# A change to a kernel

A Trainium2 kernel in raw Bass. Each change is traced through the code before it is run; then its result is given, and at the end why.

## The inputs

The reference program's inputs, by name, type and shape:

~~~text
x: float32 [6250, 256]
src: int32 [106250]
dst: int32 [106250]
node_type_24: int32 [6250]
L0_gnn_emb: float32 [24, 256]
L0_gnn_le_W1: float32 [1024, 512]
L0_gnn_le_b1: float32 [1024]
L0_gnn_ln_g: float32 [1024]
L0_gnn_ln_b: float32 [1024]
L0_gnn_le_W2: float32 [256, 1024]
L0_gnn_le_b2: float32 [256]
L0_gnn_W1: float32 [256, 256]
L0_gnn_al1: float32 [4, 64]
L0_gnn_ar1: float32 [4, 64]
L0_gnn_b1: float32 [256]
L0_gnn_W2: float32 [256, 256]
L0_gnn_al2: float32 [4, 64]
L0_gnn_ar2: float32 [4, 64]
L0_gnn_b2: float32 [256]
L0_ffn_W_fx: float32 [256, 512]
L0_ffn_b_fx: float32 [512]
L0_ffn_W_x: float32 [256, 512]
L0_ffn_b_x: float32 [512]
L0_ffn_W_slice: float32 [64, 64]
L0_ffn_b_slice: float32 [64]
L0_ffn_W_q: float32 [64, 64]
L0_ffn_W_k: float32 [64, 64]
L0_ffn_W_v: float32 [64, 64]
L0_ffn_W_out: float32 [512, 256]
L0_ffn_b_out: float32 [256]
L0_ffn_temperature: float32 [1, 8, 1, 1]
~~~

## The kernel

This version passes the check below. Parts that the changes do not touch are left out, as marked.

~~~python
from contextlib import ExitStack
import concourse.bass as bass
from concourse import mybir
ALU = mybir.AluOpType
ACT = mybir.ActivationFunctionType
AX = mybir.AxisListType
F32 = mybir.dt.float32
BF16 = mybir.dt.bfloat16
I32 = mybir.dt.int32
DVE_ONLY = (mybir.EngineType.DVE,)
ACT_ONLY = (mybir.EngineType.Activation,)
P = 128
# ... lines 13 to 15 left out
FF = 1024
NT = -(-N // P)
# ... lines 18 to 34 left out
class Core:
    def __init__(self, nc, ctx, dram):
        self.nc, self.ctx, self.d = nc, ctx, dram
    def sem(self, name):
        return self.ctx.enter_context(self.nc.semaphore(name))
    def sb(self, name, shape, dt=F32):
        return self.ctx.enter_context(self.nc.sbuf_tensor(name, shape, dt))
def sems(nc, ctx, *names):
    return [ctx.enter_context(nc.semaphore(n)) for n in names]
def over_tiles(eng, body):
    body(0, 0)
    with eng.Fori(0, (NT - 1) // 2) as k:
# ... lines 47 to 50 left out
def constants_and_weights(c):
    nc, d = c.nc, c.d
    with ExitStack() as ctx:
        def sb(name, shape, dt=F32):
            return ctx.enter_context(nc.sbuf_tensor(name, shape, dt))
# ... lines 56 to 93 left out
        with nc.Block() as block:
            @block.sync
            def _(sp):
                def load(dst, src):
                    sp.dma_start(dst, src).then_inc(loaded, 16)
                    n_loaded[0] += 16
                with nc.allow_non_contiguous_dma(reason="short vectors"):
# ... lines 101 to 109 left out
                    load(c.ln_g[:], d["ln_g"].rearrange("(k p) -> p k", p=P))
                    load(c.ln_b[:], d["ln_b"].rearrange("(k p) -> p k", p=P))
# ... lines 112 to 256 left out
                              start=k == 0, stop=k == 1)
                done(m)
                for i in range(2):
                    for k in range(2):
                        for o in range(2):
                            m = M(pm[2 + i][:, 8 * k:8 * k + 8], gw[i][:, o, k * P:(k + 1) * P], attn[i][:, o, :],
                                  start=o == 0, stop=o == 1)
                    done(m)
                pe.wait_ge(v_step, 57)
                for k in range(8):
                    if k >= 2:
                        pe.wait_ge(v_step, 59 + k - 2)
                    for cc in range(2):
                        m = M(pm[4 + k % 2][:, 0:ROW], le2[:, cc, k * P:(k + 1) * P], gext1[:, cc, :],
                              start=cc == 0, stop=cc == 1)
                    done(m)
                for cc in range(2):
                    m = M(pm[6][:, 0:ROW], le2_bw[:, cc, :], gext1[:, cc, :], start=cc == 0, stop=cc == 1)
                done(m)
                for k in range(2):
                    for h in range(SH):
                        m = M(pm[k][:, h * SG:(h + 1) * SG], wxT[:, h, k * P:(k + 1) * P], wsl[:], start=True, stop=True)
                    done(m)
                for h in range(SH):
                    m = M(pm[7][:, h * SG:(h + 1) * SG], bx_w[:, h, :], wsl[:], start=True, stop=True)
                done(m)
                M(pm[2][:], one_row[:], base_f[0:1, 0:512], start=True, stop=True)
                m = M(pm[3][:, 0:ET - 512], one_row[:], base_f[0:1, 512:ET], start=True, stop=True)
                done(m)
                for g in range(7):
                    rows = min(P, ET - g * P)
                    pe.wait_ge(v_step, 73 if g < 2 else 75 + 2 * (g - 2))
                    q = pm[4 + g % 2]
                    T(q[:, 0:rows], src_f[0:rows, g, :], c.ident[0:rows, 0:rows])
                    m = T(q[:, 256:256 + rows], rel_f[0:rows, g, :], c.ident[0:rows, 0:rows])
                    done(m)
def encode(c):
    nc, d = c.nc, c.d
    with ExitStack() as ctx:
        def sb(name, shape, dt=F32):
            return ctx.enter_context(nc.sbuf_tensor(name, shape, dt))
        x = [sb(f"x{i}", [P, D]) for i in range(2)]
        lab = [sb(f"lab{i}", [96, P], I32) for i in range(2)]
        hot = [sb(f"hot{i}", [96, P], BF16) for i in range(2)]
        xn = [sb(f"xn{i}", [P, D]) for i in range(2)]
        xnT = [sb(f"xnT{i}", [P, D]) for i in range(2)]
        zn = [sb(f"zn{i}", [P, FF]) for i in range(2)]
        yT = [sb(f"yT{i}", [P, FF]) for i in range(2)]
        fe = [sb(f"fe{i}", [P, ROW]) for i in range(2)]
        st = [sb(f"st{i}", [P, 32]) for i in range(2)]
        junk = sb("junk", [P, ET])
        tile_f = [sb(f"tile_f{i}", [P, 1]) for i in range(2)]
        tile_i = [sb(f"tile_i{i}", [P, 1], I32) for i in range(2)]
        rows = [sb(f"rows{i}", [P, P], I32) for i in range(2)]
        cnt = [sb(f"cnt{i}", [P, 1]) for i in range(2)]
        start_f = [sb(f"start_f{i}", [P, 1]) for i in range(2)]
        start_i = [sb(f"start_i{i}", [P, 1], I32) for i in range(2)]
        p_xT = ctx.enter_context(nc.psum_tensor("p_xT", [P, 512], F32))
        p_z = [ctx.enter_context(nc.psum_tensor(f"p_z{i}", [P, 2, 512], F32)) for i in range(2)]
        p_zT = ctx.enter_context(nc.psum_tensor("p_zT", [P, 2, 512], F32))
        p_fe = ctx.enter_context(nc.psum_tensor("p_fe", [P, 512], F32))
        in_ = sems(nc, ctx, "x_in0", "x_in1")
        stored = sems(nc, ctx, "fe_stored0", "fe_stored1")
        scattered = sems(nc, ctx, "er_scattered0", "er_scattered1")
        found = sems(nc, ctx, "rows_in0", "rows_in1")
        (chain, xn_ready, hot_ready, z_half, xT_done, xT_ready, z_done, var_x, std_x, var_z, std_z, scale_z, zn_ready,
         zT_done, yT_ready, fe_done, fe_ready, tile_ready, start_ready) = sems(
            nc, ctx, "chain", "xn_ready", "hot_ready", "z_half", "xT_done", "xT_ready", "z_done", "var_x", "std_x",
            "var_z", "std_z", "scale_z", "zn_ready", "zT_done", "yT_ready", "fe_done", "fe_ready", "tile_ready",
            "start_ready")
        free_x, counted = sems(nc, ctx, "free_x", "counted")
        with nc.Block() as block:
            @block.sync
            def _(sp):
                def store(j, q):
                    sp.wait_ge(fe_ready, j + 1)
                    sp.dma_start(d["table1"][bass.ds(j * P, P), :], fe[q][:]).then_inc(stored[q], 16)
                def load(j, q, n=P):
                    sp.wait_ge(free_x, j + 1)
                    sp.dma_start(x[q][0:n, :], d["x"][bass.ds(j * P, n), :]).then_inc(in_[q], 16)
                    at = d["labels"]
                    sp.dma_start(lab[q][:], at[bass.ds(j * P, P)].unsqueeze(0).broadcast_to([96, P])).then_inc(in_[q], 16)
                sp.sem_inc(free_x, 2)
                load(0, 0)
                load(1, 1)
                with sp.Fori(0, (NT - 3) // 2) as k:
                    load(2 * k + 2, 0)
                    store(2 * k, 0)
                    load(2 * k + 3, 1)
                    store(2 * k + 1, 1)
                load(NT - 1, 0, TAIL)
                for j in range(NT - 3, NT):
                    store(j, j % 2)
                for q in range(2):
                    sp.wait_ge(stored[q], 16 * len(range(q, NT, 2)))
            @block.gpsimd
            def _(pool):
                def fetch(j, q):
                    pool.wait_ge(tile_ready, j + 1)
                    pool.nop(nofuse=True)
                    nc.gpsimd.indirect_dma_start(
                        out=rows[q][:], out_offset=None, in_=d["dst"],
                        in_offset=bass.IndirectOffsetOnAxis(ap=tile_i[q][:], axis=0)).then_inc(found[q], 16)
                def scatter(j, q, n=P):
                    pool.wait_ge(fe_ready, j + 1)
                    pool.wait_ge(start_ready, j + 1)
                    pool.nop(nofuse=True)
                    nc.gpsimd.indirect_dma_start(
# ... lines 365 to 382 stand in the diff
                    V.tensor_scalar(hot[q][:], lab[q][:], c.klass[0:96, :], None, ALU.is_equal).then_inc(hot_ready, 1)
                    dve.wait_ge(chain, 4 * j + 1)
                    dve.nop(nofuse=True)
                    V.bn_aggr(s[:, 6:8], s[:, 0:6]).then_inc(var_x, 1)
                    V.tensor_scalar(junk[:], c.base_bc[:], c.nid[:, bass.ds(j, 1)], 0.0, ALU.is_lt, ALU.add,
                                    accum_out=tile_f[q][:]).then_inc(chain, 1)
                    dve.wait_ge(chain, 4 * j + 2)
# ... lines 390 to 395 stand in the diff
                    V.tensor_scalar(xn[q][:], x[q][:], s[:, 6:7], s[:, 9:10], ALU.subtract,
                                    ALU.mult).then_inc(xn_ready, 1)
                    dve.wait_ge(xn_ready, j + 1)
                    dve.sem_inc(free_x, 1)
                def norm_z(j, q):
                    s = st[q]
                    dve.wait_ge(z_done, j + 1)
                    V.bn_stats(s[:, 10:16], p_z[q][:, 0, :])
                    V.bn_stats(s[:, 16:22], p_z[q][:, 1, :]).then_inc(z_half, 1)
                    dve.wait_ge(z_half, 2 * j + 1)
                    dve.nop(nofuse=True)
                    V.bn_aggr(s[:, 22:24], s[:, 10:22]).then_inc(var_z, 1)
                    dve.wait_ge(std_z, j + 1)
                    V.reciprocal(s[:, 25:26], s[:, 24:25]).then_inc(z_half, 1)
                    dve.wait_ge(z_half, 2 * j + 2)
                    V.scalar_tensor_tensor(out=s[:, 26:27], in0=s[:, 22:23], scalar=-1.0, in1=s[:, 25:26],
                                           op0=ALU.mult, op1=ALU.mult).then_inc(scale_z, 1)
                    dve.wait_ge(scale_z, j + 1)
                    V.tensor_scalar(zn[q][:, 0:512], p_z[q][:, 0, :], s[:, 25:26], s[:, 26:27], ALU.mult,
                                    ALU.add).then_inc(zn_ready, 1)
                def edge_start(j, q):
                    if not (isinstance(j, int) and j < 2):
                        dve.wait_ge(scattered[q], (j - q) * 8)
                    dve.wait_ge(found[q], 16 * (j // 2 + 1) if isinstance(j, int) else (j + 2 - q) * 8)
                    V.tensor_scalar(junk[:, 0:P], rows[q][:], c.nid[:, bass.ds(j, 1)], 0.0, ALU.is_lt, ALU.add,
                                    accum_out=cnt[q][:]).then_inc(counted, 1)
                    dve.wait_ge(counted, 2 * j + 1)
                    V.scalar_tensor_tensor(out=start_f[q][:], in0=tile_f[q][:], scalar=float(P), in1=cnt[q][:],
                                           op0=ALU.mult, op1=ALU.add).then_inc(counted, 1)
                    dve.wait_ge(counted, 2 * j + 2)
                    V.tensor_copy(start_i[q][:], start_f[q][:]).then_inc(start_ready, 1)
                    V.tensor_copy(c.start[:, bass.ds(j, 1)], start_f[q][:])
                def features(j, q):
                    if not (isinstance(j, int) and j < 2):
                        dve.wait_ge(stored[q], (j - q) * 8)
# ... lines 431 to 460 stand in the diff
                    s = st[q]
                    act.wait_ge(var_z, j + 1)
                    A(s[:, 24:25], s[:, 23:24], ACT.Sqrt, bias=c.eps[:]).then_inc(std_z, 1)
# ... lines 464 to 486 stand in the diff
                M, T = nc.tensor.matmul, nc.tensor.transpose
                def xT(j, q):
                    pe.wait_ge(xn_ready, j + 1)
                    for k in range(2):
                        t = T(p_xT[:, k * P:(k + 1) * P], xn[q][:, k * P:(k + 1) * P], c.ident[:])
                    t.then_inc(xT_done, 1)
                def z(j, q):
                    pe.wait_ge(xT_ready, j + 1)
                    pe.wait_ge(hot_ready, j + 1)
                    for h in range(2):
                        cols = slice(h * 512, (h + 1) * 512)
                        for k in range(2):
                            M(p_z[q][:, h, :], xnT[q][:, k * P:(k + 1) * P], c.w1a[:, k, cols], start=k == 0, stop=False)
                        m = M(p_z[q][:, h, :], hot[q][:], c.label_rows[:, cols], start=False, stop=True)
                    m.then_inc(z_done, 1)
                def zT(j, q):
                    pe.wait_ge(zn_ready, 2 * j + 2)
                    for h in range(2):
                        for i in range(4):
                            k = 4 * h + i
                            t = T(p_zT[:, h, i * P:(i + 1) * P], zn[q][:, k * P:(k + 1) * P], c.ident[:])
                        t.then_inc(zT_done, 1)
                def fe_mm(j, q):
                    pe.wait_ge(yT_ready, 2 * j + 2)
                    if not (isinstance(j, int) and j == 0):
                        pe.wait_ge(fe_ready, j)
# ... lines 513 to 531 stand in the diff
        def sb(name, shape, dt=F32):
            return ctx.enter_context(nc.sbuf_tensor(f"{name}_{layer}", shape, dt))
        def two(name, shape, dt=F32):
            return [sb(f"{name}{i}", shape, dt) for i in range(2)]
        rows = two("rows", [P, TPB, ROW])
        scaled = sb("scaled", [P, RING, D])
        window = sb("window", [P, RING, P])
        idx_now = two("idx_now", [P, TPB], I32)
        er = two("er_now", [BP, P])
        el = sb("el", [P, BP])
        dst_i = two("dst_i", [BP, P + 2], I32)
        cut = sb("cut", [BP, P + 1])
        fst = sb("fst", [BP, P])
        e0 = sb("e0", [BP, P])
        e = sb("e", [BP, P])
        run_max = sb("run_max", [BP, P])
        node_max = sb("node_max", [BP, P])
        full_max = sb("full_max", [BP, P])
        down = sb("down", [BP, P])
        prob = sb("prob", [BP, P])
        last_max = sb("last_max", [BP, TPB])
        carried = sb("carried", [HEADS, NB * TPB + 1])
        brought = sb("brought", [HEADS, TPB])
        spread_junk = sb("spread_junk", [BP, TPB])
        carry = sb("carry", [BP, 1])
        fade = sb("fade", [BP, 1])
        fade_t = sb("fade_t", [BP, TPB])
        wt = two("wt", [P, BP])
        fades = two("fades", [P, 3, TPB])
        kept = sb("kept", [P, 2, 3])
        er_at = sb("er_at", [P, EPP, HEADS])
        spread = sb("spread", [P, HEADS, EPP])
        first_id = sb("first_id", [P, 1], I32)
        first_row = sb("first_row", [P, ROW])
        first = sb("first", [P, RING, 3])
        p_part = [ctx.enter_context(nc.psum_tensor(f"p_part{i}_{layer}", [P, 512], F32)) for i in range(RING)]
        p_e = ctx.enter_context(nc.psum_tensor(f"p_e_{layer}", [P, 512], F32))
        p_carry = ctx.enter_context(nc.psum_tensor(f"p_carry_{layer}", [P, 512], F32))
        p_w = ctx.enter_context(nc.psum_tensor(f"p_w_{layer}", [P, 512], F32))
        p_fade = ctx.enter_context(nc.psum_tensor(f"p_fade_{layer}", [P, 512], F32))
        names = ["idx_ready", "el_ready", "eT_done", "link", "last_ready", "last_done", "brought_ready",
                 "brought_done", "down_ready", "carry_ready", "exp_done", "fade_done", "fade_ready", "w_done",
                 "fadeT_done", "w_ready", "scaled_ready", "mm_done", "kept_ready", "taken", "fixed",
                 "copied", "psum_zero"]
        S = dict(zip(names, sems(nc, ctx, *(f"{n}_{layer}" for n in names))))
        moved, row_in, scanned = sems(nc, ctx, *(f"{n}_{layer}" for n in ("er_moved", "row_in", "scanned")))
        gathered = sems(nc, ctx, *(f"gathered{i}_{layer}" for i in range(2)))
        loaded = sems(nc, ctx, *(f"batch_in{i}_{layer}" for i in range(2)))
        PREP = TPB - 23
        ZEROED = RING + (2 if layer == 1 else 1)
        LEAD = RING - 1
        def ring(q, s):
            return (q * TPB + s) % RING
        with nc.Block() as block:
            @block.sync
            def _(sp):
                def load(b, q):
                    sp.wait_ge(S["down_ready"], b + 1)
                    ee, dd = d[f"er_edge{layer}"], d["dst_seq"]
                    sp.dma_start(er[q][:], ee.rearrange("h (b t e) -> b t h e", t=TPB, e=P)[bass.ds(b, 1)].rearrange(
                        "b t h e -> (b t) h e")).then_inc(loaded[q], 16)
                    sp.dma_start(dst_i[q][:], d["dst_over"][bass.ds(b * TPB, TPB), :].unsqueeze(1).broadcast_to(
                        [TPB, HEADS, P + 2])).then_inc(loaded[q], 16)
                at = d["dst_seq"]
                with nc.allow_non_contiguous_dma(reason="one id per partition"):
                    sp.dma_start(first_id[:], bass.AP(at.tensor, at.offset + 1, [[EPP, P], [1, 1]])).then_inc(moved, 16)
                sp.wait_ge(moved, 16)
                sp.dma_start(er_at[:], d[f"er_start{layer}"].rearrange("(p a) h -> p a h", p=P)).then_inc(moved, 16)
                for h in range(HEADS):
                    sp.wait_ge(scanned, h + 1)
                    sp.dma_start(d[f"er_edge{layer}"][h].rearrange("(p a) -> p a", p=P), spread[:, h, :]).then_inc(moved, 16)
                sp.wait_ge(moved, 16 * (2 + HEADS))
                sp.sem_inc(S["down_ready"], 2)
                with sp.Fori(0, PAIRS) as k:
                    load(2 * k, 0)
                    load(2 * k + 1, 1)
            @block.gpsimd
            def _(pool):
                pool.wait_ge(moved, 16)
                nc.gpsimd.indirect_dma_start(
                    out=first_row[:], out_offset=None, in_=d[f"table{layer}"],
                    in_offset=bass.IndirectOffsetOnAxis(ap=first_id[:], axis=0)).then_inc(row_in, 16)
                with pool.Fori(0, PAIRS) as k:
# ... lines 615 to 626 left out
            def _(dve):
# ... lines 628 to 688 left out
                def scale(q, s):
# ... lines 690 to 707 left out
                def batch(b, q, ahead, more=False):
                    steps = prep(b + 1, 1 - q) if ahead else {}
# ... lines 710 to 712 left out
                    for s in range(TPB):
# ... lines 714 to 719 left out
                        scales = ahead or s + LEAD < TPB
# ... lines 721 to 725 left out
                        if scales:
                            if s == TPB - LEAD:
                                dve.wait_ge(S["w_ready"], 2 * b + 4)
                            scale(*to)
# ... lines 730 to 749 left out
                for s in range(LEAD):
                    make_window(s, 0, s)
                    scale(0, s)
                with dve.Fori(0, PAIRS - 1) as k:
# ... lines 754 to 758 left out
            def _(act):
                A = nc.scalar.activation
                def prep(b, q):
                    def pick():
                        act.wait_ge(gathered[q], (b + 2 - q) * 8 * TPB)
                        A(el[:].rearrange("p (t h) -> p t h", h=HEADS), rows[q][:, :, D:D + HEADS],
                          ACT.Copy).then_inc(S["el_ready"], 1)
                    def probs():
                        act.wait_ge(S["down_ready"], b + 3)
                        A(prob[:], down[:], ACT.Exp).then_inc(S["exp_done"], 1)
                        A(fade[:], full_max[:, 0:1], ACT.Exp, bias=carry[:], scale=-1.0).then_inc(S["fade_done"], 1)
                    def copy_out():
                        act.wait_ge(S["w_done"], b + 1)
                        A(wt[q][:], p_w[:, 0:BP], ACT.Copy).then_inc(S["w_ready"], 1)
                        act.wait_ge(S["fadeT_done"], b + 1)
                        A(fades[q][:].rearrange("p a t -> p (a t)"), p_fade[:, 0:3 * TPB],
                          ACT.Copy).then_inc(S["w_ready"], 1)
                    return {PREP: pick, PREP + 16: probs, PREP + 19: copy_out}
                def batch(b, q, ahead):
                    steps = prep(b + 1, 1 - q) if ahead else {}
                    for s in range(TPB):
# ... lines 780 to 786 left out
                        A(c.acc[:, :, bass.ds(at[s % 8] + 1, P - 1)],
# ... lines 788 to 794 left out
                with act.Fori(0, PAIRS - 1) as k:
# ... lines 796 to 800 left out
            def _(pe):
# ... lines 802 to 828 left out
                def batch(b, q, ahead):
                    steps = prep(b + 1, 1 - q) if ahead else {}
# ... lines 831 to 847 left out
                with pe.Fori(0, PAIRS - 1) as k:
# ... lines 849 to 852 left out
def end_of_layer(c, ctx, tag, block_bias):
    nc = c.nc
    def sb(name, shape):
        return ctx.enter_context(nc.sbuf_tensor(f"{name}_{tag}", shape, F32))
# ... lines 857 to 878 left out
    def pick(act, j, q):
        if isinstance(j, int) and j == 0:
# ... lines 881 to 892 left out
    def relu(act, j, q):
        act.wait_ge(avg_ready, j + 1)
        for a in range(2):
            i = nc.scalar.activation(hT[q][:, a, :], avg[q][:, a, :], ACT.Relu,
                                     bias=c.gat_b[:, block_bias, a:a + 1])
        i.then_inc(hT_ready, 1)
    def ends(act):
        pick(act, 0, 0)
        with act.Fori(0, (NT - 1) // 2) as k:
# ... lines 902 to 907 left out
def second_features(c):
    nc, d = c.nc, c.d
    with ExitStack() as ctx:
# ... lines 911 to 917 left out
        with nc.Block() as block:
            @block.sync
            def _(sp):
                def store(j, q):
                    sp.wait_ge(fe_ready, j + 1)
                    sp.dma_start(d["table2"][bass.ds(j * P, P), :], fe[q][:]).then_inc(stored[q], 16)
                move_sums(sp)
                over_tiles(sp, store)
# ... lines 926 to 928 left out
            def _(pool):
                def scatter(j, q, n=P):
                    pool.wait_ge(fe_ready, j + 1)
                    pool.nop(nofuse=True)
                    nc.gpsimd.indirect_dma_start(
                        out=d["er_start2"], out_offset=bass.IndirectOffsetOnAxis(ap=start_i[q][0:n, :], axis=0),
                        in_=fe[q][0:n, D + HEADS:ROW], in_offset=None).then_inc(scattered[q], 16)
                with pool.Fori(0, (NT - 1) // 2) as k:
                    scatter(2 * k, 0)
                    scatter(2 * k + 1, 1)
                scatter(NT - 1, 0, TAIL)
# ... lines 940 to 942 left out
            def _(dve):
                def features(j, q):
                    if not (isinstance(j, int) and j < 2):
# ... lines 946 to 950 left out
                def tile(j, q, ahead=True):
                    if ahead:
                        average(dve, j + 1, 1 - q)
                    features(j, q)
# ... lines 955 to 958 left out
                with dve.Fori(1, (NT - 1) // 2) as k:
                    tile(2 * k, 0)
                    tile(2 * k + 1, 1)
                tile(NT - 1, 0, ahead=False)
# ... lines 963 to 966 left out
            def _(pe):
# ... lines 968 to 973 left out
                with pe.Fori(0, (NT - 1) // 2) as k:
# ... lines 975 to 979 left out
def join(c):
    nc, d = c.nc, c.d
    with ExitStack() as ctx:
        def two(name, shape):
            return [ctx.enter_context(nc.sbuf_tensor(f"{name}{i}", shape, F32)) for i in range(2)]
        x = two("jx", [P, D])
        x2 = two("jx2", [P, D])
        st = two("jst", [P, 8])
# ... lines 988 to 993 left out
        with nc.Block() as block:
            @block.sync
            def _(sp):
                def load(j, q, n=P):
                    sp.dma_start(x[q][0:n, :], d["x"][bass.ds(j * P, n), :]).then_inc(in_[q], 16)
                def store(j, q):
                    sp.wait_ge(x2_ready, j + 1)
                    sp.dma_start(d["x2"][bass.ds(j * P, P), :], x2[q][:]).then_inc(stored[q], 16)
# ... lines 1002 to 1004 left out
                with sp.Fori(0, (NT - 3) // 2) as k:
                    for q in range(2):
                        store(2 * k + q, q)
                        load(2 * k + 2 + q, q)
                store(NT - 3, 0)
                load(NT - 1, 0, TAIL)
                store(NT - 2, 1)
                store(NT - 1, 0)
# ... lines 1013 to 1015 left out
            def _(dve):
                V = nc.vector
                def add(j, q):
                    s = st[q]
                    if not (isinstance(j, int) and j < 2):
# ... lines 1021 to 1024 left out
                def variance(j, q):
                    s = st[q]
# ... lines 1027 to 1034 left out
                def tile(j, q, ahead=True):
                    add(j, q)
                    if ahead:
                        average(dve, j + 1, 1 - q)
                    variance(j, q)
# ... lines 1040 to 1043 left out
                with dve.Fori(1, (NT - 1) // 2) as k:
                    tile(2 * k, 0)
                    tile(2 * k + 1, 1)
                tile(NT - 1, 0, ahead=False)
# ... lines 1048 to 1050 left out
            def _(act):
                ends(act)
                act.wait_ge(kept, NT)
                nc.scalar.activation(c.rstd[:], c.rstd[:], ACT.Sqrt, bias=c.eps[:]).then_inc(std_ready, 1)
            @block.tensor
            def _(pe):
# ... lines 1057 to 1062 left out
                with pe.Fori(0, (NT - 1) // 2) as k:
# ... lines 1064 to 1068 left out
def slice_block(c):
    nc, d = c.nc, c.d
    with ExitStack() as ctx:
        def sb(name, shape, dt=F32):
            return ctx.enter_context(nc.sbuf_tensor(name, shape, dt))
# ... lines 1074 to 1085 left out
def slice_weights(c, x2, swT, p_sum, bank):
    nc, d = c.nc, c.d
    with ExitStack() as ctx:
        def two(name, shape):
            return [ctx.enter_context(nc.sbuf_tensor(f"{name}{i}", shape, F32)) for i in range(2)]
# ... lines 1091 to 1107 left out
        with nc.Block() as block:
            @block.sync
            def _(sp):
                def load(j, q):
                    if not (isinstance(j, int) and j < 2):
                        sp.wait_ge(in_[q], (j - q) * 8)
                    sp.dma_start(x2[:, bass.ds(j, 1), :].rearrange("p a n -> p (a n)"),
                                 d["x2"][bass.ds(j * P, P), :]).then_inc(in_[q], 16)
                load(0, 0)
                load(1, 1)
                with sp.Fori(1, (NT - 1) // 2) as k:
# ... lines 1119 to 1124 left out
            def _(dve):
# ... lines 1126 to 1143 left out
                def tile(j, r, ahead=4):
                    sums(j, r % 2)
                    if ahead > 3:
                        if not (isinstance(j, int) and j == 0):
                            dve.wait_ge(t_done, j)
                        norm(j + 3, (r + 3) % 4)
                    if ahead > 2:
                        biased(j + 2, r % 2)
# ... lines 1152 to 1160 left out
                with dve.Fori(1, NT // 4 - 1) as k:
                    for r in range(4):
                        tile(4 * k + r, r)
                for j in range(NT - 5, NT):
                    tile(j, j % 4, ahead=NT - j)
            @block.gpsimd
            def _(pool):
# ... lines 1168 to 1176 left out
                with pool.Fori(0, (NT - 3) // 2) as k:
# ... lines 1178 to 1185 left out
            def _(act):
                A = nc.scalar.activation
                def copy_x(j, q):
                    act.wait_ge(xT_done, j + 1)
                    A(xnT[q][:].rearrange("p k n -> p (k n)"), p_xT[:, 0:D], ACT.Copy).then_inc(xT_ready, 1)
                def exp(j, q):
                    act.wait_ge(low_ready, j + 1)
                    A(ex[q][:], low[q][:], ACT.Exp).then_inc(ex_ready, 1)
                def keep(j, q):
                    act.wait_ge(t_done, j + 1)
                    A(swT[:, :, bass.ds(j * P, P)], p_t[:].rearrange("p (k n) -> p k n", k=4),
                      ACT.Copy).then_inc(swT_ready, 1)
                def tile(j, q, ahead=4):
                    if ahead > 3:
                        copy_x(j + 3, 1 - q)
                    keep(j, q)
                    if ahead > 2:
                        exp(j + 2, q)
                for j in range(3):
                    copy_x(j, j % 2)
                exp(0, 0)
                exp(1, 1)
                with act.Fori(0, (NT - 3) // 2) as k:
                    tile(2 * k, 0)
                    tile(2 * k + 1, 1)
                for j in range(NT - 3, NT):
                    tile(j, j % 2, ahead=NT - j)
            @block.tensor
            def _(pe):
                M, T = nc.tensor.matmul, nc.tensor.transpose
                def turn_x(j, r):
                    pe.wait_ge(xn_ready, j + 1)
                    if not (isinstance(j, int) and j == 0):
# ... lines 1219 to 1222 left out
                def logits(j, q):
                    pe.wait_ge(xT_ready, j + 1)
                    if not (isinstance(j, int) and j < 2):
# ... lines 1226 to 1240 left out
                def tile(j, r, ahead=4):
                    if ahead > 2:
                        logits(j + 2, r % 2)
                    if ahead > 3:
                        turn_x(j + 3, (r + 3) % 4)
                    slices(j, r, first=isinstance(j, int) and j == 0, last=ahead == 1)
# ... lines 1247 to 1254 left out
                with pe.Fori(1, NT // 4 - 1) as k:
                    for r in range(4):
                        tile(4 * k + r, r)
                for j in range(NT - 5, NT):
                    tile(j, j % 4, ahead=NT - j)
def slice_attention(c, vp, p_sum, bank):
    nc, d = c.nc, c.d
    with ExitStack() as ctx:
        def sb(name, shape, dt=F32):
            return ctx.enter_context(nc.sbuf_tensor(name, shape, dt))
# ... lines 1265 to 1286 left out
        with nc.Block() as block:
# ... lines 1288 to 1333 left out
            def _(act):
                act.wait_ge(v_step, dv("low"))
                nc.scalar.activation(ex[:], lg[:], ACT.Exp, scale=float(SD) ** -0.5).then_inc(exp_done, 1)
# ... lines 1337 to 1375 left out
def output(c, x2, swT, vp):
    nc, d = c.nc, c.d
    with ExitStack() as ctx:
        def two(name, shape):
            return [ctx.enter_context(nc.sbuf_tensor(f"{name}{i}", shape, F32)) for i in range(2)]
# ... lines 1381 to 1386 left out
        with nc.Block() as block:
            @block.scalar
            def _(act):
                def copy(j, q):
                    if not (isinstance(j, int) and j < 2):
# ... lines 1392 to 1395 left out
                with act.Fori(1, (NT - 1) // 2) as k:
# ... lines 1397 to 1400 left out
            def _(pool):
                def add(j, q):
                    if not (isinstance(j, int) and j < 2):
# ... lines 1404 to 1408 left out
                with pool.Fori(1, (NT - 1) // 2) as k:
# ... lines 1410 to 1413 left out
            def _(pe):
                def mm(j, q):
                    pe.wait_ge(w_ready, j + 1)
                    if not (isinstance(j, int) and j < 2):
# ... lines 1418 to 1423 left out
                with pe.Fori(1, (NT - 1) // 2) as k:
# ... lines 1425 to 1428 left out
            def _(dve):
                def add(j, q):
                    if not (isinstance(j, int) and j < 2):
# ... lines 1432 to 1437 left out
                with dve.Fori(1, (NT - 1) // 2) as k:
# ... lines 1439 to 1442 left out
            def _(sp):
                def store(j, q, n=P):
                    sp.wait_ge(y_ready, j + 1)
                    sp.dma_start(d["out"][bass.ds(j * P, n), :], y[q][0:n, :]).then_inc(stored[q], 16)
                with sp.Fori(0, (NT - 1) // 2) as k:
                    store(2 * k, 0)
                    store(2 * k + 1, 1)
                store(NT - 1, 0, TAIL)
                for q in range(2):
                    sp.wait_ge(stored[q], 16 * len(range(q, NT, 2)))
def build(nc, dram):
    with ExitStack() as ctx:
# ... lines 1455 to 1467 left out
        with ExitStack() as gnn:
# ... lines 1469 to 1482 left out
            with ExitStack() as enc:
# ... lines 1484 to 1489 left out
                c.ln_g = c.sb("ln_g", [P, 8])
                c.ln_b = c.sb("ln_b", [P, 8])
# ... lines 1492 to 1502 left out
_GNN = ["emb", "le_W1", "le_b1", "ln_g", "ln_b", "le_W2", "le_b2", "W1", "al1", "ar1", "b1", "W2", "al2", "ar2", "b2"]
# ... lines 1504 to 1539 left out
~~~

## The check

Each version is built for the chip and then run in the instruction-level simulator with its race detector on. The run must end, and the outputs must be finite and agree with the reference within bounds. A version can fail by a data race, a semaphore race, a deadlock, NaN or inf, wrong values, a read of memory that it has not written, or a refusal by the build. The simulator fills memory that was never written with NaN and refuses most reads of bytes that still belong to an earlier tile. The race detector takes semaphore waits and drains, with what follows from them, as order. Queue order serves between TensorE's matmuls and transposes, except in the row-tile case below; on another engine it does not order a compute instruction's write after an earlier compute instruction's read, whatever the distance. It also counts as data races, when nothing orders them, two engines on one PSUM bank and 32-partition quadrant, reads included; two matmuls from different row tiles of one tiling mode into one bank and quadrant; and two Pool instructions in which different Q7 cores both read or both write the same 16 partitions, the cores being counted from each operand's start partition. A wait on an engine's compute instruction covers its earlier compute instructions. Most reads of SBUF or PSUM bytes last written under another tensor's name are refused, padding included.

## Change 1, to the kernel above

~~~diff
--- before.py
+++ after.py
@@ -365,18 +365,22 @@
                         out=d["er_start1"], out_offset=bass.IndirectOffsetOnAxis(ap=start_i[q][0:n, :], axis=0),
                         in_=fe[q][0:n, D + HEADS:ROW], in_offset=None).then_inc(scattered[q], 16)
                 fetch(0, 0)
-                with pool.Fori(0, (NT - 1) // 2) as k:
-                    fetch(2 * k + 1, 1)
+                fetch(1, 1)
+                with pool.Fori(0, (NT - 3) // 2) as k:
+                    fetch(2 * k + 2, 0)
                     scatter(2 * k, 0)
-                    fetch(2 * k + 2, 0)
+                    fetch(2 * k + 3, 1)
                     scatter(2 * k + 1, 1)
+                fetch(NT - 1, 0)
+                scatter(NT - 3, 0)
+                scatter(NT - 2, 1)
                 scatter(NT - 1, 0, TAIL)
                 for q in range(2):
                     pool.wait_ge(scattered[q], 16 * len(range(q, NT, 2)))
             @block.vector
             def _(dve):
                 V = nc.vector
-                def norm_x(j, q):
+                def stats_x(j, q):
                     dve.wait_ge(in_[q], 16 * (2 * (j // 2) + 2) if isinstance(j, int) else (j + 2 - q) * 16)
                     s = st[q]
                     V.bn_stats(s[:, 0:6], x[q][:]).then_inc(chain, 1)
@@ -390,6 +394,8 @@
                     V.tensor_scalar(tile_f[q][:], tile_f[q][:], -1.0, 0.0, ALU.add, ALU.max).then_inc(chain, 1)
                     dve.wait_ge(chain, 4 * j + 3)
                     V.tensor_copy(tile_i[q][:], tile_f[q][:]).then_inc(tile_ready, 1)
+                def norm_x(j, q):
+                    s = st[q]
                     dve.wait_ge(std_x, j + 1)
                     V.reciprocal(s[:, 9:10], s[:, 8:9]).then_inc(chain, 1)
                     dve.wait_ge(chain, 4 * j + 4)
@@ -431,30 +437,34 @@
                         dve.wait_ge(scattered[q], (j - q) * 8)
                     dve.wait_ge(fe_done, j + 1)
                     V.tensor_tensor(fe[q][:], p_fe[:, 0:ROW], c.bias1[:], ALU.add).then_inc(fe_ready, 1)
-                def tile(j, q, ahead=True, behind=True):
+                def tile(j, q, ahead=True):
                     norm_z(j, q)
+                    edge_start(j, q)
                     if ahead:
-                        norm_x(j + 1, 1 - q)
-                    edge_start(j, q)
-                    if behind:
+                        stats_x(j + 2, q)
+                    if not (isinstance(j, int) and j == 0):
                         features(j - 1, 1 - q)
-                norm_x(0, 0)
-                tile(0, 0, behind=False)
-                tile(1, 1)
-                tile(2, 0)
+                    if ahead:
+                        norm_x(j + 2, q)
+                for j in range(2):
+                    stats_x(j, j)
+                    norm_x(j, j)
+                for j in range(3):
+                    tile(j, j % 2)
                 with dve.Fori(1, (NT - 3) // 2) as k:
                     tile(2 * k + 1, 1)
                     tile(2 * k + 2, 0)
-                tile(NT - 2, 1)
+                tile(NT - 2, 1, ahead=False)
                 tile(NT - 1, 0, ahead=False)
                 features(NT - 1, 0)
             @block.scalar
             def _(act):
                 A = nc.scalar.activation
-                def head(j, q):
+                def std(j, q):
                     s = st[q]
                     act.wait_ge(var_x, j + 1)
                     A(s[:, 8:9], s[:, 7:8], ACT.Sqrt, bias=c.eps[:]).then_inc(std_x, 1)
+                def copy_x(j, q):
                     act.wait_ge(xT_done, j + 1)
                     A(xnT[q][:], p_xT[:, 0:D], ACT.Copy).then_inc(xT_ready, 1)
                 def mid(j, q):
@@ -464,23 +474,29 @@
                     act.wait_ge(scale_z, j + 1)
                     A(zn[q][:, 512:1024], p_z[q][:, 1, :], ACT.Identity, bias=s[:, 26:27],
                       scale=s[:, 25:26]).then_inc(zn_ready, 1)
-                def tail(j, q):
-                    for h in range(2):
-                        act.wait_ge(zT_done, 2 * j + h + 1)
-                        for i in range(4):
-                            k = 4 * h + i
-                            a = A(yT[q][:, k * P:(k + 1) * P], p_zT[:, h, i * P:(i + 1) * P], ACT.Relu,
-                                  bias=c.ln_b[:, k:k + 1], scale=c.ln_g[:, k:k + 1])
-                        a.then_inc(yT_ready, 1)
+                def rise(j, q, h):
+                    act.wait_ge(zT_done, 2 * j + h + 1)
+                    for i in range(4):
+                        k = 4 * h + i
+                        a = A(yT[q][:, k * P:(k + 1) * P], p_zT[:, h, i * P:(i + 1) * P], ACT.Relu,
+                              bias=c.ln_b[:, k:k + 1], scale=c.ln_g[:, k:k + 1])
+                    a.then_inc(yT_ready, 1)
                 def tile(j, q, ahead=True):
                     mid(j, q)
+                    rise(j, q, 0)
                     if ahead:
-                        head(j + 1, 1 - q)
-                    tail(j, q)
-                head(0, 0)
-                with act.Fori(0, (NT - 1) // 2) as k:
+                        std(j + 2, q)
+                    rise(j, q, 1)
+                    if ahead:
+                        copy_x(j + 2, q)
+                for j in range(2):
+                    std(j, j)
+                    copy_x(j, j)
+                with act.Fori(0, (NT - 3) // 2) as k:
                     tile(2 * k, 0)
                     tile(2 * k + 1, 1)
+                tile(NT - 3, 0)
+                tile(NT - 2, 1, ahead=False)
                 tile(NT - 1, 0, ahead=False)
             @block.tensor
             def _(pe):
@@ -513,19 +529,23 @@
                     for k in range(8):
                         m = M(p_fe[:, 0:ROW], yT[q][:, k * P:(k + 1) * P], c.fused[:, k, :], start=k == 0, stop=k == 7)
                     m.then_inc(fe_done, 1)
+                def tile(j, q, ahead=2):
+                    zT(j, q)
+                    if ahead > 0:
+                        z(j + 1, 1 - q)
+                    if ahead > 1:
+                        xT(j + 2, q)
+                    fe_mm(j, q)
                 xT(0, 0)
                 z(0, 0)
-                with pe.Fori(0, (NT - 1) // 2) as k:
-                    xT(2 * k + 1, 1)
-                    zT(2 * k, 0)
-                    z(2 * k + 1, 1)
-                    fe_mm(2 * k, 0)
-                    xT(2 * k + 2, 0)
-                    zT(2 * k + 1, 1)
-                    z(2 * k + 2, 0)
-                    fe_mm(2 * k + 1, 1)
-                zT(NT - 1, 0)
-                fe_mm(NT - 1, 0)
+                xT(1, 1)
+                for j in range(3):
+                    tile(j, j % 2)
+                with pe.Fori(1, (NT - 3) // 2) as k:
+                    tile(2 * k + 1, 1)
+                    tile(2 * k + 2, 0)
+                tile(NT - 2, 1, ahead=1)
+                tile(NT - 1, 0, ahead=0)
 def edges(c, layer):
     nc, d = c.nc, c.d
     with ExitStack() as ctx:
~~~

### Trace

1. The diff, hunk by hunk.
- gpsimd: `fetch(1, 1)` moves to the prologue. The loop becomes `Fori(0, (NT - 3) // 2)` with `fetch(2k+2)`, `scatter(2k)`, `fetch(2k+3)`, `scatter(2k+1)`, then an epilogue. It touches rows, tile_i, tile_ready, found and scattered.
- vector: `norm_x` splits into `stats_x` (x, lab, hot, st columns 0:8, tile_f, tile_i) and `norm_x` (std_x, reciprocal, xn, free_x). The tile becomes norm_z(j), edge_start(j), stats_x(j+2), features(j-1), norm_x(j+2).
- scalar: `head` splits into `std` and `copy_x`, and `tail` becomes `rise` per half. The lead is now two tiles.
- tensor: a `tile` of zT(j), z(j+1), xT(j+2), fe_mm(j), with xT(1) in the prologue.
- sync: no hunk. Its load and store lines stay as printed.

2. Does the `chain` count survive the split? stats_x(0), norm_x(0), stats_x(1), norm_x(1) come first, then one pair per tile. Each j gives increments 4j+1, 4j+2 and 4j+3 in stats_x and 4j+4 in norm_x. No other j enters between the halves, because norm_z, edge_start and features do not increment chain. For j=2 the values are 9, 10, 11, 12, which match `4 * j + 1` through `4 * j + 4`. The counts hold.

3. Is hot[q] overwritten under z(j)? stats_x(2, 0) writes hot[0], which z(0) reads. It follows `dve.wait_ge(z_done, j + 1)` in norm_z(0), and z_done 1 comes with the last matmul of z(0). Ordered. For tile_f[0], edge_start(0) reads it and then waits counted 2 before stats_x(2). For tile_i[0], fetch(0) reads it, and edge_start(0) waits found[0] 16. Both close.

4. xn[q], p_xT and xnT[q]. norm_x(2) writes xn[0], read by xT(0). It waits std_x 3, from std(2), which follows rise(0, 0) waiting zT_done 1, and PE issues zT(0) after xT(0) and xT(1). xT(2) writes p_xT, read by copy_x(1), and z(1) just ahead of it on PE waits xT_ready 2. copy_x(2) writes xnT[0], read by z(0), and waits xT_done 3, later on PE. The Trainium skill page on PSUM says that MATMULs start and complete in program order, so the last one covers z(0). All three are ordered.

5. PSUM banks: p_xT takes 1, p_z 4, p_zT 2 and p_fe 1, eight in all, unchanged. z(j+1) writes p_z[1-q], whose readers belong to j-1. It follows zT(j), which waits zn_ready 2j+2, so both readers of j-1 have finished. While ACT reads p_zT half 0, PE writes half 1, a different bank. zT(j+1) writes half 0 only after zn_ready 2j+4, and ACT raises its share after rise(j, 1). No collision.

6. Statistics columns in st[q]: stats_x(2) writes 0:8 while ACT uses 23:27 for tile 0, which are disjoint. Column 8 is written by std(2) after var_x 3, which comes later on DVE than reciprocal(0). Closed.

7. Pool: fetch(2, 0) waits tile_ready 3, raised by the last instruction of stats_x(2), after edge_start(0) read rows[0] and waited on counted. The DMA write to rows[0] is ordered. fetch(2) stands ahead of scatter(0), and tile_ready 3 does not need scatter(0), because stats_x(2) runs before any features call. fetch(3) follows scatter(0), which waits fe_ready 1. Edge_start(3) needs fetch(3) only in DVE tile 3, after features(0). By itself this queue adds no cycle.

8. The x and lab loads on sync are unchanged: `load(0, 0)`, `load(1, 1)`, then in the loop `load(2 * k + 2, 0)`, `store(2 * k, 0)`, `load(2 * k + 3, 1)`, `store(2 * k + 1, 1)`. A wait on SP holds everything behind it. Does the new DVE order still meet this one? Trip k=0: load(2) waits free_x 3, given by `sem_inc(free_x, 2)` plus norm_x(0), so it issues. store(0) waits fe_ready 1. load(3) stands behind it.

9. DVE by hand.
- Prologue: in_[0] ≥ 32 and in_[1] ≥ 32 are met by loads 0 and 1.
- tile(0): norm_z(0), edge_start(0), then stats_x(2) waits in_[0] ≥ 16*(2*1+2) = 64, met by load(2). With j == 0 there is no features call. norm_x(2) then raises free_x to 5.
- tile(1): norm_z(1) waits z_done 2 and edge_start(1) waits found[1] 16, both reachable. Then stats_x(3, 1) waits in_[1] ≥ 16*(2*1+2) = 64. Load(1) gave 32, and the other 32 come only from load(3, 1).

10. Who lets load(3) issue? SP sits at store(0), `sp.wait_ge(fe_ready, j + 1)`, at least 1. The only increment of fe_ready in this block is the tensor_tensor in features. features(0) is called from tile(1) after `stats_x(j + 2, q)`. So DVE waits on in_[1] for load(3), load(3) waits behind store(0), and store(0) waits for features(0) behind that DVE wait. No other engine increments in_[1] or fe_ready.

11. Did the old order avoid this? Old tile(1) ran norm_x(2) and then features(0), and load(3) was first needed in tile(2), after fe_ready was 1. The hoist of the stats by one more tile removes that slack.

12. Can a different schedule escape it? Free_x is already large enough for load(3), and DMA timing does not matter, since all three links are program order or semaphore waits. If NT is at least 5, load(3) lies in the SP loop and the cycle is certain. NT's value is in lines left out, but the `NT // 4 - 1` and `NT - 5` loops later in the kernel imply more than five tiles.

13. Weighing: the buffer, bank and count checks of steps 2 to 7 close, so nothing is expected to be reported ahead of the stall. The cycle of step 10 is met in the second tile of the encoder on every schedule. The forecast is a hang.

Verdict before the run: it deadlocks (chance of passing: 3 in 100).

### Result

The version deadlocked.

~~~text
DeadlockException: Deadlock detected!
simulate(): machine quiescent with 12 timeline(s) still parked — deadlock:
  Core 0: SP waits for DVE, DVE waits for SP.
  The program has branches, so an instruction said to be still to come may never run.
  Core 0: SP is stuck at I-12726 (FusedRegOps, just before kernel.py:333): fe_ready (Sem132) is 0 and must be >= 1. DVE I-697 (TensorTensor, kernel.py:439) would add 1, but comes 7 instructions after I-686, where DVE is stuck; 6 more instructions would add to it.
  Core 0: DVE is stuck at I-686 (BNStats, kernel.py:386): x_in1 (Sem109) is 32 and must be >= 64. SP I-493 (DMACopy, kernel.py:336) would add 16, but comes 4 instructions after I-12726, where SP is stuck; 1 more instruction would add to it.
  Core 0: ACT is stuck at I-1019 (Activation, kernel.py:466): var_x (Sem123) is 3 and must be >= 4. DVE I-690 (BNStatsAggregate, kernel.py:390) would add 1, but comes 3 instructions after I-686, where DVE is stuck; 3 more instructions would add to it.
  Core 0: PL is
~~~

## Trying a fix

Step 10 names this cycle: SP's fe_ready 0 against 1 is store(0); DVE's x_in1 32 against 64 is stats_x(3, 1). ACT's var_x 3 against 4 follows; the PL line is cut. The unchanged sync order needs load(j + 2) before store(j - 1) throughout.

~~~diff
--- before.py
+++ after.py
@@ -340,11 +340,14 @@
                 load(0, 0)
                 load(1, 1)
-                with sp.Fori(0, (NT - 3) // 2) as k:
-                    load(2 * k + 2, 0)
+                load(2, 0)
+                with sp.Fori(0, (NT - 5) // 2) as k:
+                    load(2 * k + 3, 1)
                     store(2 * k, 0)
-                    load(2 * k + 3, 1)
+                    load(2 * k + 4, 0)
                     store(2 * k + 1, 1)
+                load(NT - 2, 1)
+                store(NT - 5, 0)
                 load(NT - 1, 0, TAIL)
-                for j in range(NT - 3, NT):
+                for j in range(NT - 4, NT):
                     store(j, j % 2)
                 for q in range(2):
~~~

Load(j + 2) now precedes store(j - 1) and waits only for norm_x(j), in DVE tile j - 2 or the prologue, so the cycle opens. The loop loads 3 to NT - 3 and stores 0 to NT - 6; the epilogue supplies the rest once. Free_x still guards x and lab, and stored totals stay unchanged. No second cycle shows among PE, ACT, DVE and Pool; a hidden race is the remaining risk, and a pass is expected. Chance of passing: 90 in 100.

The patched version passed the check.

The run confirms that the new load order opens the cycle, and the race detector reported nothing; the patched version was not run on a chip. The patch cures the fault and keeps the whole change. Each load's `free_x` is raised before the next store's `fe_ready`. The try's ranges of loads and stores rest on an odd `NT` of at least 7; its value is in lines left out, though `load(NT - 1, 0, TAIL)` implies that it is odd. "waits only for norm_x(j)" is true of its own wait; load(j + 2) also stands behind store(j - 2), whose `fe_ready` comes from DVE tile j - 1, before stats_x(j + 2). Calling `features` before `stats_x` would open this cycle too: it keeps the lead of two tiles and gives up only the place of the statistics ahead of `features` (not run).

## Why change 1 failed

The rule comes from the message and the code: a wait holds everything queued behind it on its engine. The old lead of one tile kept the order of loads and stores on SP safe; a lead of two, with `stats_x` ahead of `features`, needs each load from load(3) on one store earlier. The Trainium skill's page on debugging hangs names unsatisfiable semaphore waits as a cause of hangs. A chip would stall too, whatever the timing (not run).

The trace in hindsight. The forecast was right. Step 10 decided it, with the two counts of step 9. Step 12 rested on `NT`, whose value is left out; the message settles that `load(3)` exists and lies behind SP's wait in `store(0)`. The failing run does not test the orderings closed in steps 2 to 7 beyond the stall. The patched version keeps that DVE, ACT, PE and Pool code and passes, which supports them in the simulator.

To carry over. When a change moves the wait for a load ahead of other work, walk the loading queue and check that this load does not stand behind a wait that can be met, directly or through other engines, only after the consuming wait.
